# Two-step one-hot batching on the vector engine, a later slot for the hidden matmul, and a new end-of-super signal

A Trainium2 kernel in raw Bass, reviewed for correctness before it was run.

## The reference

~~~python
import numpy as np
import jax
import jax.numpy as jnp
def _softmax(x, axis=-1):
    return jax.nn.softmax(x, axis=axis)
def _gelu(x):
    return jax.nn.gelu(x, approximate=True)
def _silu(x):
    return jax.nn.silu(x)
def _sigmoid(x):
    return jax.nn.sigmoid(x)
def _layernorm(x, axis=-1, eps=1e-05):
    m = jnp.mean(x, axis=axis, keepdims=True)
    v = jnp.var(x, axis=axis, keepdims=True)
    return (x - m) / jnp.sqrt(v + eps)
def _scatter_add(tgt, idx, src, axis=0):
    return tgt.at[idx].add(src)
def _segment_sum(src, seg, n):
    return jax.ops.segment_sum(src, seg, n)
kernel_name = 'mk_gnn_resnorm_d1_gnn_r8_71a1ea'
def setup_inputs(seed: int=0):
    np.random.seed(seed)
    _w = jnp.asarray
    def _rec_inputs():
        import jax
        import jax.numpy as jnp
        _gk = jax.random.key(seed)
        x = 0.0001712 + 1 * jax.random.normal(jax.random.fold_in(_gk, 1), (12500, 16), jnp.float32)
        src = jax.random.randint(jax.random.fold_in(_gk, 2), (400000,), 0, 12500, jnp.int32)
        dst = jnp.minimum((12500 * jax.random.uniform(jax.random.fold_in(_gk, 3), (400000,)) ** 2.0).astype(jnp.int32), 99999)
        _o = jnp.argsort(dst, stable=True)
        src = src[_o]
        dst = dst[_o]
        edge_attr_13 = 2.91757e-06 + 0.999892 * jax.random.normal(jax.random.fold_in(_gk, 12), (400000, 13), jnp.float32)
        return (x, src, dst, edge_attr_13)
    x, src, dst, edge_attr_13 = _rec_inputs()
    def _L0_gnn_setup():
        import jax, jax.numpy as jnp
        import numpy as np
        N = 6250
        E = 100000
        NC = 16
        FDIM = 13
        HID = 32
        NREPEATS = 2
        def _gru_cell(x, h, w_ih, w_hh, b_ih, b_hh):
            gi = x @ w_ih.T + b_ih
            gh = h @ w_hh.T + b_hh
            i_r, i_z, i_n = jnp.split(gi, 3, axis=1)
            h_r, h_z, h_n = jnp.split(gh, 3, axis=1)
            r = jax.nn.sigmoid(i_r + h_r)
            z = jax.nn.sigmoid(i_z + h_z)
            n = jnp.tanh(i_n + r * h_n)
            return (1.0 - z) * n + z * h
        key = jax.random.key(seed)
        ks = jax.random.split(key, 10)
        hx = jax.random.normal(ks[0], (N, NC), dtype=jnp.float32)
        edgefeats = jax.random.normal(ks[1], (E, FDIM), dtype=jnp.float32)
        edge_src = jax.random.randint(ks[2], (E,), 0, N, dtype=jnp.int32)
        edge_dst = jax.random.randint(ks[3], (E,), 0, N, dtype=jnp.int32)
        fnet_w1 = jax.random.normal(ks[4], (FDIM, HID), dtype=jnp.float32) * (1.0 / np.sqrt(FDIM))
        fnet_b1 = jnp.zeros((HID,), dtype=jnp.float32)
        fnet_w2 = jax.random.normal(ks[5], (HID, NC * NC), dtype=jnp.float32) * (0.1 / np.sqrt(HID))
        fnet_b2 = jnp.zeros((NC * NC,), dtype=jnp.float32)
        gru_w_ih = jax.random.normal(ks[6], (3 * NC, NC), dtype=jnp.float32) * (1.0 / np.sqrt(NC))
        gru_w_hh = jax.random.normal(ks[7], (3 * NC, NC), dtype=jnp.float32) * (1.0 / np.sqrt(NC))
        gru_b_ih = jnp.zeros((3 * NC,), dtype=jnp.float32)
        gru_b_hh = jnp.zeros((3 * NC,), dtype=jnp.float32)
        return {'hx': hx, 'edgefeats': edgefeats, 'edge_src': edge_src, 'edge_dst': edge_dst, 'fnet_w1': fnet_w1, 'fnet_b1': fnet_b1, 'fnet_w2': fnet_w2, 'fnet_b2': fnet_b2, 'gru_w_ih': gru_w_ih, 'gru_w_hh': gru_w_hh, 'gru_b_ih': gru_b_ih, 'gru_b_hh': gru_b_hh}
    _L0_gnn_all = _L0_gnn_setup()
    _L0_gnn_in = {k: v for k, v in _L0_gnn_all.items() if k in ('fnet_w1', 'fnet_b1', 'fnet_w2', 'fnet_b2', 'gru_w_ih', 'gru_w_hh', 'gru_b_ih', 'gru_b_hh')}
    del _L0_gnn_all
    return {'x': x, 'src': src, 'dst': dst, 'edge_attr_13': edge_attr_13, 'L0_gnn_fnet_w1': _L0_gnn_in['fnet_w1'], 'L0_gnn_fnet_b1': _L0_gnn_in['fnet_b1'], 'L0_gnn_fnet_w2': _L0_gnn_in['fnet_w2'], 'L0_gnn_fnet_b2': _L0_gnn_in['fnet_b2'], 'L0_gnn_gru_w_ih': _L0_gnn_in['gru_w_ih'], 'L0_gnn_gru_w_hh': _L0_gnn_in['gru_w_hh'], 'L0_gnn_gru_b_ih': _L0_gnn_in['gru_b_ih'], 'L0_gnn_gru_b_hh': _L0_gnn_in['gru_b_hh']}
def reference(x, src, dst, edge_attr_13, L0_gnn_fnet_w1, L0_gnn_fnet_b1, L0_gnn_fnet_w2, L0_gnn_fnet_b2, L0_gnn_gru_w_ih, L0_gnn_gru_w_hh, L0_gnn_gru_b_ih, L0_gnn_gru_b_hh):
    import jax
    import jax.numpy as jnp
    def _L0_gnn_ref(hx, edgefeats, edge_src, edge_dst, fnet_w1, fnet_b1, fnet_w2, fnet_b2, gru_w_ih, gru_w_hh, gru_b_ih, gru_b_hh):
        import jax, jax.numpy as jnp
        import numpy as np
        N = 6250
        E = 100000
        NC = 16
        FDIM = 13
        HID = 32
        NREPEATS = 2
        def _gru_cell(x, h, w_ih, w_hh, b_ih, b_hh):
            gi = x @ w_ih.T + b_ih
            gh = h @ w_hh.T + b_hh
            i_r, i_z, i_n = jnp.split(gi, 3, axis=1)
            h_r, h_z, h_n = jnp.split(gh, 3, axis=1)
            r = jax.nn.sigmoid(i_r + h_r)
            z = jax.nn.sigmoid(i_z + h_z)
            n = jnp.tanh(i_n + r * h_n)
            return (1.0 - z) * n + z * h
        n_nodes, nc = hx.shape
        w = jax.nn.relu(edgefeats @ fnet_w1 + fnet_b1) @ fnet_w2 + fnet_b2
        W = w.reshape(-1, nc, nc)
        deg = jax.ops.segment_sum(jnp.ones((edge_dst.shape[0],), hx.dtype), edge_dst, num_segments=n_nodes)
        inv_deg = 1.0 / jnp.maximum(deg, 1.0)
        for _ in range(NREPEATS):
            xj = hx[edge_src]
            m = jnp.einsum('ei,eio->eo', xj, W)
            agg = jax.ops.segment_sum(m, edge_dst, num_segments=n_nodes)
            agg = agg * inv_deg[:, None]
            hx = _gru_cell(agg, hx, gru_w_ih, gru_w_hh, gru_b_ih, gru_b_hh)
        return hx
    x = _layernorm(x + _L0_gnn_ref(x, edge_attr_13, src, dst, L0_gnn_fnet_w1, L0_gnn_fnet_b1, L0_gnn_fnet_w2, L0_gnn_fnet_b2, L0_gnn_gru_w_ih, L0_gnn_gru_w_hh, L0_gnn_gru_b_ih, L0_gnn_gru_b_hh), axis=-1)
    return x
_drawn_inputs = setup_inputs
def setup_inputs(seed=0):
    import zlib
    import numpy as np
    out = dict(_drawn_inputs(seed))
    spreads = {'L0_gnn_fnet_b1': (0.0, 2.0),
     'L0_gnn_fnet_b2': (0.0, 0.1),
     'L0_gnn_gru_b_ih': (0.0, 0.1),
     'L0_gnn_gru_b_hh': (0.0, 0.1)}
    factors = {'edge_attr_13': 3.022, 'L0_gnn_fnet_w1': 3.017}
    for name, (base, spread) in spreads.items():
        noise = np.random.default_rng([zlib.crc32(name.encode()), seed]).standard_normal(out[name].shape)
        drawn = base * np.exp(spread * noise) if base else spread * noise
        out[name] = jnp.asarray(drawn.astype(out[name].dtype))
    for name, factor in factors.items():
        out[name] = (out[name] * factor).astype(out[name].dtype)
    return out
~~~

## The kernel before

This version passed the check below.

Parts that the change does not touch are left out, as marked.

~~~python
from contextlib import ExitStack
import concourse.bass as bass
from concourse import mybir
P = 128
BANK = 512
F32 = mybir.dt.float32
I32 = mybir.dt.int32
U32 = mybir.dt.uint32
ALU = mybir.AluOpType
ACT = mybir.ActivationFunctionType
AX_X = mybir.AxisListType.X
WIN = 10
SPAN = 144
XWIN = 64
TPB = 16
BPS = 4
TPS = TPB * BPS
HT = BPS * 2
HPS = TPS // HT
TSETS = 2
TQ = TPB // TSETS
STEPS_OF = HPS // TSETS
BPR = 2
GROUPS = 8
CNT = 32
SPLIT = 3
AHEAD = 2 * BPS
CHUNK = 12
LN_EPS = 1e-5
BY_PE = ((3, 3, 3, 3, 3, 3, 3, 3), (3, 3, 3, 4, 3, 3, 3, 4))
LEAD = 4
DUO = 2
DUOS = TQ // DUO
ROW32 = 32
LOOP_PAIRS = 7
GT = [max(r[k] for r in BY_PE) for k in range(HPS)]
TG = sum(GT)
SOURCES = [max(GT[k] for k in range(m, HPS, 2)) for m in range(2)]
SLOTS = max(GT)
PICKED = 2560
PARTS = 2
LOW_BITS = 12
AR = 28
KB = 4
WHOLE = 3
TAIL = 64
CUT = 320
SIDE = 64
# ... lines 49 to 53 left out
def gnn_program(nc, x, x_t, src_tiles, src_pe_rows, src_pe_cols, dst_rows, dst_tiles, ef_t, w1_diag, w2_io, w2_oi,
                gates, gate_b, mix_w, out):
    N, C = x.shape
    NSUP = dst_rows.shape[0]
    SE = TPS * P
    EFR = ef_t.shape[1]
    HA = w2_oi.shape[0]
    HID = HA - 1
    WC = C * C
    CA = C + 1
    EDGE_TILES = 3125
    NBLK = NSUP * BPS
    NR = NBLK // BPR
    TPR = TPB * BPR
    NT = NSUP * TPS
    PAIRS = NSUP // 2
    FILL_ROWS = ROW32 - DUO * WIN
    HEAD = P * WHOLE * AR
    TAIL_FULL = (N - HEAD) // AR
    ROUNDS = 2
    NS, RP, JN = 4, 98, 4
    GW = RP * JN
    GN = NS * GW
    HALF = GW // 2
    DEG_ROWS = GROUPS * NS * 2
    RJ = NS * JN
    LAST_P = (N - (GROUPS - 1) * GN - (NS - 1) * GW) // JN
    ZW = 218
# ... lines 82 to 113 left out
    table2 = nc.dram_tensor("h_rows", [GROUPS * GN, C], F32, kind="Internal").ap()
    meta_d = nc.dram_tensor("meta_d", [2, NBLK], I32, kind="Internal").ap()
    base_d = nc.dram_tensor("base_d", [NR, TPR], F32, kind="Internal").ap()
    low_d = nc.dram_tensor("low_d", [NR, BPR], F32, kind="Internal").ap()
    key_d = nc.dram_tensor("key_d", [NSUP, TG * P], I16, kind="Internal").ap()
    h_d = nc.dram_tensor("h_d", [NSUP, P, TPS * HA], F32, kind="Internal").ap()
    shift_d = nc.dram_tensor("shift_d", [TQ, NR, 2 * BPR], F32, kind="Internal").ap()
    with ExitStack() as ctx:
        def sb(name, shape, dt=F32):
            return ctx.enter_context(nc.sbuf_tensor(name, shape, dt))
        def ps(name, shape):
            return ctx.enter_context(nc.psum_tensor(name, shape, F32))
        def sem(name):
            return ctx.enter_context(nc.semaphore(name))
# ... lines 128 to 218 left out
        side_n = spare[:, PICKED:PICKED + GN]
        rows = xg[:].rearrange("p k t c -> p (k t c)")[0:RP, 0:GROUPS * RJ * C].rearrange(
            "p (g j c) -> p g j c", g=GROUPS, j=RJ)
        cent = fan[:].rearrange("p k a b c -> p (k a b c)")[0:RP, 0:GROUPS * RJ * C].rearrange(
            "p (g j c) -> p g j c", g=GROUPS, j=RJ)
        ps_all = ps("ps_all", [P, 8 * BANK])
        ps_p = [ps_all[:, b * BANK:(b + 1) * BANK] for b in (0, 1)]
        ps_h = ps_all[:, 2 * BANK:3 * BANK]
        ps_g = [ps_all[:, b * BANK:b * BANK + AR * C] for b in (3, 6, 5, 2)]
        ps_agg = ps_all[:, 4 * BANK:5 * BANK]
        ps_own = [ps_agg[:, lo:lo + BPS * DUO * CA].rearrange("p (b w) -> p b w", b=BPS)
                  for lo in (TPB * WIN, TPB * WIN + BPS * DUO * CA)]
        ps_mix = ps_all[:, 7 * BANK:8 * BANK]
        ps_x = ps_all[:, 4 * BANK:5 * BANK]
        iota_ps = ps_all[:, 7 * BANK:7 * BANK + SPAN]
        hot = ps_all[:, 7 * BANK + SPAN:7 * BANK + SPAN + 2 * HT * WIN].rearrange(
            "p (k t n) -> p k t n", k=2, n=WIN)
        R_BANK, Z_BANK, IN_BANK0, _, TR_BANK0 = (BANK * b for b in range(5))
        side_banks = [BANK * b for b in (3, 6, 5)]
        ps_inv = ps_all[:, 6 * BANK:7 * BANK]
        I_R, I_Z, I_N, H_R, H_Z, H_N = range(6)
        def rows_of(rnd):
            return CNT + 1 if rnd == 0 else 2 * C
        def side(rnd, b):
            lo = SIDE * (b % 2) if rnd == 0 else 2 * C * b
            return slice(lo, lo + rows_of(rnd))
        def ps_window(rnd, b, bank=4):
            return ps_all[side(rnd, b), bank * BANK:bank * BANK + SPAN]
        def visits(rnd):
            return BPS // 2 if rnd == 0 else 1
        def scattered(rnd, s, b):
            return (visits(0) * NSUP if rnd else 0) + s * visits(rnd) + (b // 2 + 1 if rnd == 0 else 1)
# ... lines 251 to 339 left out
        NET_LOADS = 2 + BPS
        LANES = ((0, WIN), (WIN, WIN), (2 * WIN, WIN), (3 * WIN, ROW32 - 3 * WIN))
        LANE_LOADS = len(LANES) * DUOS - 1
        GRU_LOADS = 3
        SIDES = 3 * NS
        SIDE_FROM, SIDE_EACH = 2, 2
        FILLED_NET = 1
        FILLED_TAIL = 2
        NODE_LOADS = (5, 3)
# ... lines 349 to 381 left out
        def is_first(i, par):
            return isinstance(i, int) and i == 0 and par == 0
        def is_last(i):
            return isinstance(i, int) and i == PAIRS
        def wait_pos(eng, s, value):
# ... lines 387 to 389 left out
        def _(sp):
            def loads_of_later():
# ... lines 392 to 398 left out
                sp.wait_ge(s_meta_w, 32)
                sp.dma_start(meta[0:1, 0:2 * NBLK], meta_d.rearrange("k n -> (k n)").unsqueeze(0)).then_inc(s_meta, 16)
                for q in range(DUOS):
                    for u in range(DUO):
                        lo, many = q * ROW32 + u * WIN, WIN + (FILL_ROWS if u == DUO - 1 else 0)
                        sp.dma_start(slot_of[lo:lo + many, :],
                                     shift_d[DUO * q + u].rearrange("r g -> (r g)").unsqueeze(0)
                                     .to_broadcast([many, NSUP * 2 * BPS])).then_inc(s_slot, 16)
                sp.dma_start(gate_w[:], gates).then_inc(s_gru, 16)
                sp.dma_start(bias[:], gate_b).then_inc(s_gru, 16)
                sp.dma_start(mix[:], mix_w).then_inc(s_gru, 16)
            for rnd in range(ROUNDS):
                def emit(i, par, rnd=rnd):
                    sup = 2 * i + par
                    done = rnd * NSUP + sup - 1
                    buf, _ = ring(rnd, i, par)
                    wait_pos(sp, s_super, done)
                    sp.dma_start(idx[:, buf, :], src_tiles[bass.ds(sup * P, P), :]).then_inc(s_idx[buf], 16)
                    if is_last(i) and rnd == 0:
                        sp.dma_start(h_of, x_t).then_inc(s_mh, 16)
# ... lines 419 to 421 left out
                    if rnd == 0:
                        if is_first(i, par):
                            sp.dma_start(ef[:, buf], ef_t[bass.ds(sup, 1)].rearrange("a r k e -> r (a k) e")).then_inc(
                                s_ef[buf], 16)
                        if not is_last(i):
                            wait_pos(sp, s_h, sup * HPS)
                            sp.dma_start(ef[:, 1 - buf], ef_t[bass.ds(sup + 1, 1)].rearrange("a r k e -> r (a k) e")).then_inc(
                                s_ef[1 - buf], 16)
                    if is_first(i, par) and rnd == 0:
# ... lines 431 to 444 left out
                    if not is_last(i):
# ... lines 446 to 448 left out
                        sp.dma_start(keys[:, 1 - buf, :],
                                     key_d[bass.ds(sup + 1, 1), :].to_broadcast([P, TG * P])).then_inc(
                                         s_keys[1 - buf], 16)
                    if rnd == 0 and isinstance(i, int) and i == 0 and par == 1:
# ... lines 453 to 457 left out
                    if rnd == 0 and isinstance(i, int) and i == 0 and par == 1:
                        sp.wait_ge(s_staged, 1)
                        for lo, many in ((0, SIDE), (SIDE, CNT + 1)):
                            sp.dma_start(acc_all[lo:lo + many, :].rearrange("a (n w) -> a n w", w=ZW),
                                         agg_t[0:many, 1].rearrange("a b c -> a (b c)")[:, 0:ZW].unsqueeze(1)
                                         .to_broadcast([many, (N + SPAN) // ZW, ZW])).then_inc(s_acc, 16)
                    if rnd > 0:
                        if is_first(i, par):
# ... lines 466 to 470 left out
                        sp.dma_start(h_sb[:, buf].rearrange("p t k -> p (t k)"),
                                     h_d[bass.ds(sup, 1)].rearrange("a p w -> p (a w)")).then_inc(s_h_in[buf], 16)
                    if is_first(i, par) and rnd > 0:
                        sp.wait_ge(s_g, pe_total(rnd))
# ... lines 475 to 482 left out
                if rnd == 0:
# ... lines 484 to 487 left out
                    for m in range(2):
                        row = SIDE * m + CNT
                        sp.dma_start(deg_two[:, m], acc_all[row:row + 1, 0:GROUPS * GN].rearrange("a (r w) -> a r w", w=HALF)
                                     ).then_inc(s_deg, 16)
            sp.wait_ge(s_super, ROUNDS * NSUP - 1)
            sp.wait_ge(s_p, (ROUNDS * NSUP - 1) * HPS)
            for c in range(NS):
# ... lines 495 to 503 left out
        def _(pool):
            pool.iota(lane[0:WIN, :], [[1, 1]], base=0, channel_multiplier=1,
                      allow_small_or_imprecise_dtypes=True).then_inc(s_iota, 1)
            pool.iota(iota[:], [[1, SPAN]], base=0, channel_multiplier=0,
                      allow_small_or_imprecise_dtypes=True).then_inc(s_iota, 1)
            pool.iota(neg_key[:, 0:WHOLE], [[-AR, WHOLE]], base=0, channel_multiplier=-AR * WHOLE,
                      allow_small_or_imprecise_dtypes=True).then_inc(s_iota, 1)
            pool.iota(neg_key[0:TAIL, WHOLE:KB], [[0, 1]], base=-HEAD, channel_multiplier=-AR,
                      allow_small_or_imprecise_dtypes=True).then_inc(s_iota, 1)
            pool.wait_ge(s_iota, 4)
            pool.iota(neg_key[TAIL:P, WHOLE:KB], [[0, 1]], base=-HEAD, channel_multiplier=-AR,
                      allow_small_or_imprecise_dtypes=True).then_inc(s_iota, 1)
            pool.wait_ge(s_iota, 5)
            pool.memset(ident[:], 0.0)
# ... lines 518 to 520 left out
            for rnd in range(ROUNDS):
# ... lines 522 to 524 left out
                def emit(i, par, rnd=rnd, rows_of=rows_of):
                    sup = 2 * i + par
                    buf, use = ring(rnd, i, par)
                    pool.wait_ge(s_idx[buf], 16 * use)
                    wait_pos(pool, s_super, rnd * NSUP + sup - 1)
                    for k in range(HPS):
                        if not (rnd == 0 and isinstance(i, int) and i == 0):
# ... lines 532 to 545 left out
                if rnd < ROUNDS - 1:
                    for c in range(NS):
                        pool.wait_ge(s_norm, NS * rnd + c + 1)
                        nodes = acc_all[:, 0:GROUPS * GN].rearrange("a (g n) -> a g n", g=GROUPS)[:, :, c * GW:(c + 1) * GW]
                        pool.memset(nodes, 0.0).then_inc(s_zero, 1)
                    pool.memset(acc_all[:, GROUPS * GN:N + SPAN], 0.0).then_inc(s_zero, 1)
        @block.scalar
        def _(act):
# ... lines 554 to 562 left out
            def relu(sup, buf, k):
                act.wait_ge(s_h, sup * HPS + k + 1)
                act.activation(h_sb[:, buf, k * HT:(k + 1) * HT, :].rearrange("p t k -> p (t k)"),
                               ps_h[:, 0:HT * HA], ACT.Relu).then_inc(s_relu, 1)
            def keep_products(sup, k):
                act.wait_ge(s_p, sup * HPS + k + 1)
                act.copy(pev[:, :, 2 * k:2 * k + 2, :].rearrange("p i u n -> p u i n"),
                         ps_p[k % 2][:, 0:2 * C * WIN].rearrange("p (u i n) -> p u i n", u=2, i=C)).then_inc(s_pev, 1)
            def keep_agg(sup):
                act.wait_ge(s_agg, sup + 1)
                act.copy(agg_sb[:].rearrange("p j q w -> p (j q) w")[:, :, 0:DUO * WIN],
                         ps_agg[:, 0:TPB * WIN].rearrange("p (q w) -> p q w", w=DUO * WIN)).then_inc(s_agg_sb, 1)
            def keep_turned(sup, buf):
                act.wait_ge(s_turn, sup + 1)
# ... lines 577 to 579 left out
            def src_hots(rnd, i, par, s, k):
# ... lines 581 to 592 left out
                hot_of = src_hot[k % 2][:, :, 0:some * P]
                act.activation(hot_of, hot_of.bitcast(F32), ACT.Relu, bias=1.0, scale=-1.0).then_inc(s_src_hot, some)
            def keep_sides(rnd, k):
                for m in range((k - SIDE_FROM) * SIDE_EACH, (k - SIDE_FROM + 1) * SIDE_EACH):
                    act.wait_ge(s_side, SIDES * rnd + m + 1)
                    act.copy(side_kept(m), ps_all[:, side_banks[m % 3]:side_banks[m % 3] + GW]).then_inc(s_side_kept, 1)
            def pack(rnd, c):
                act.wait_ge(s_mixed, rnd * NS + c + 1)
# ... lines 601 to 618 left out
            act.dma_start(base_b, base_d.rearrange("r t -> (r t)").unsqueeze(0)
                          .to_broadcast([P, NT])).then_inc(s_base_b, 16)
            act.dma_start(low_b, low_d.rearrange("r t -> (r t)").unsqueeze(0)
                          .to_broadcast([P, NBLK])).then_inc(s_base_b, 16)
            for k in range(4, HPS):
                relu(0, 0, k)
# ... lines 625 to 679 left out
        def _(pe):
            pe.wait_ge(s_net, 16 * NET_LOADS)
            def hidden(rnd, i, par, sup, k):
                buf, use = ring(rnd, i, par)
                if k == 0:
                    pe.wait_ge(s_ef[buf], 16 * use)
                wait_pos(pe, s_relu, sup * HPS + k)
                pe.matmul(ps_h[:, 0:HT * HA], ef[:, buf, k, :], w1_sb[:],
                          start=True, stop=True).then_inc(s_h, 1)
            def gather_rows(rnd, s, k):
                for j, (n, _, _) in enumerate(pe_tiles(rnd, k)):
# ... lines 691 to 699 left out
                    last = pe.matmul(ps_g[j], src_hot[k % 2][:, WHOLE, j * P:(j + 1) * P], tail_part,
                                     start=False, stop=True)
                    last.then_inc(s_g, 1)
            def products(sup, buf, k):
                pe.wait_ge(s_fan, sup * HPS + k + 1)
                wait_pos(pe, s_pev, sup * HPS + k - 1)
                for u in range(2):
                    for b in range(BPS):
                        last = pe.matmul(
                            ps_p[k % 2][b * HID:(b + 1) * HID, u * C * WIN:(u + 1) * C * WIN],
                            h_sb[:, buf, k * HT + u * BPS + b, 0:HID],
                            fan[:, k % 2, u * BPS + b].rearrange("p i n -> p (i n)"), start=True, stop=True)
                last.then_inc(s_p, 1)
            def own_sums(rnd, sup, buf, j):
                ca = CA if rnd == 0 else C
                pe.wait_ge(s_hot_sb, sup * HPS + (j + 1) * STEPS_OF)
                wait_pos(pe, s_sums, TSETS * sup + j - 1)
                tiles = xg[:, buf].rearrange("p (j q u b) c -> p j b q u c", j=TSETS, q=DUOS, u=DUO)
                for b in range(BPS):
                    for q in range(DUOS):
                        last = pe.matmul(ps_own[j][q * ROW32:(q + 1) * ROW32, b, 0:DUO * ca], hot_sb[:, j, b, q, :],
                                         tiles[:, j, b, q, :, 0:ca], start=True, stop=True)
                last.then_inc(s_own, 1)
            def aggregate(sup):
                pe.wait_ge(s_pev, (sup + 1) * HPS)
                for i in range(C):
                    lo = (i % 2) * BPS * C
                    last = pe.matmul(ps_agg[lo:lo + BPS * C, 0:TPB * WIN], w2s[:, i, :],
                                     pev[:, i].rearrange("p t n -> p (t n)"), start=(i < 2), stop=(i >= C - 2))
                last.then_inc(s_agg, 1)
            def turn(sup):
                for j in range(TSETS):
                    last = pe.matmul(ps_agg[:, j * BPS * C:(j + 1) * BPS * C],
                                     agg_sb[:, j].rearrange("p q w -> p (q w)"), fold[:], start=True, stop=True)
                last.then_inc(s_turn, 1)
            def scatter(rnd, sup, buf, pair, bank=4):
# ... lines 736 to 763 left out
            sums_x = pe.alloc_register("sums_x")
            pe.reg_mov(sums_x, 0)
            for rnd in range(ROUNDS):
                if rnd > 0:
                    pe.wait_ge(s_rows, NS * rnd)
                def emit(i, par, rnd=rnd):
                    s = 2 * i + par
                    sup = rnd * NSUP + s
                    buf, _ = ring(rnd, i, par)
                    if rnd == 0:
                        pe.wait_ge(s_relu, (sup + 1) * HPS)
                    else:
                        pe.wait_ge(s_h_in[buf], 16 * (i + 1))
                    for k in range(HPS):
                        products(sup, buf, k)
                        if rnd == 0 and not is_last(i):
                            hidden(rnd, i + par, 1 - par, sup + 1, k)
                        if not is_first(i, par):
                            if k == 0:
                                pe.wait_ge(s_super, sup)
                                own_sums(rnd, sup - 1, 1 - buf, 1)
                                aggregate(sup - 1)
                            if k == 2:
                                pe.wait_ge(s_sums, TSETS * sup)
                                turn(sup - 1)
                            if k - 4 in range(visits(rnd)):
                                scatter(rnd, sup - 1, 1 - buf, k - 4)
                        if k == 6:
                            if not is_first(i, par):
                                pe.wait_ge(s_add, sup * BPS)
                            own_sums(rnd, sup, buf, 0)
                        if not is_last(i):
                            if is_first(i, par) and k == 0:
                                pe.wait_ge(s_parts, rnd + 1)
                            gather_rows(rnd, s + 1, k)
                        elif k >= SIDE_FROM:
                            side_gates(rnd, k)
                    if is_first(i, par) and rnd == 0:
                        pe.wait_ge(s_more, 1)
                    more = pe.value_load(meta[0:1, bass.ds(s + 2 * NBLK, 1)],
                                         min_val=0, max_val=N // XWIN + 1)
                    with pe.If(more > 0):
                        with pe.Fori(0, BPS) as b:
                            n_x = pe.value_load(meta[0:1, bass.ds(s * BPS + b + NBLK, 1)],
                                                min_val=0, max_val=N // XWIN + 1)
                            with pe.If(n_x > 0):
                                with pe.Fori(0, TPB):
                                    pe.reg_add(tiles_x, tiles_x, 1)
                                    pe.wait_ge(s_stage_x, tiles_x)
                                    pe.matmul(ps_x[0:HA, 0:P], h_x[:], ident[:],
                                              start=True, stop=True).then_inc(s_turn_x, 1)
                                    pe.wait_ge(s_ht_x, tiles_x)
                                    pe.matmul(ps_x[:, P:P + WC], h_xt[:], w2_sb[:],
                                              start=True, stop=True).then_inc(s_w_x, 1)
                                    with pe.Fori(0, n_x):
                                        pe.reg_add(sums_x, sums_x, 1)
                                        pe.wait_ge(s_hot_x, sums_x)
                                        pe.matmul(ps_x[0:CNT + 1, P + WC:P + WC + XWIN], msg_x[:], hot_x[:],
                                                  start=True, stop=True).then_inc(s_sum_x, 1)
                for_supers(pe, emit, LOOP_PAIRS)
                last_sup, (last_buf, _) = rnd * NSUP + NSUP - 1, ring(rnd, PAIRS, 0)
                pe.wait_ge(s_super, last_sup + 1)
                own_sums(rnd, last_sup, last_buf, 1)
                aggregate(last_sup)
# ... lines 828 to 888 left out
        def _(dve):
# ... lines 890 to 894 left out
            dve.memset(w2s[:], 0.0)
            dve.drain().then_inc(s_fill, 1)
            dve.memset(tail_f[0], 0.0)
            dve.drain().then_inc(s_fill, 1)
            dve.memset(eps[:], LN_EPS)
            dve.memset(msg_x[:, 0:CNT], 0.0)
# ... lines 901 to 934 left out
            link(dve.tensor_tensor(base[:], lo_hi[:, 0, :], base[:], ALU.subtract))
            dve.drain().then_inc(s_base, 1)
            dve.tensor_copy(perm[:].rearrange("s q (b j) -> s b j q", j=TSETS),
                            shift[:].rearrange("s (b j q) -> s b j q", b=BPR, j=TSETS))
# ... lines 939 to 950 left out
            dve.wait_ge(s_tab, 10)
            dve.drain().then_inc(s_tab, 1)
            def split_nodes(rnd):
                dve.wait_ge(s_node, 16 * sum(NODE_LOADS[:rnd + 1]))
# ... lines 955 to 965 left out
                for lo in range(0, AR * C, CUT):
# ... lines 967 to 970 left out
                    link(dve.tensor_tensor(tail_part[TAIL:P, lo:hi], whole[TAIL:P], upper[TAIL:P], ALU.subtract))
                dve.drain().then_inc(s_parts, 1)
            split_nodes(0)
            dve.wait_ge(s_dst, 16)
# ... lines 975 to 1003 left out
                dve.wait_ge(s_lane, 16 * LANE_LOADS)
                link(dve.tensor_scalar(slot_of[:], slot_of[:], lane[:, 0:1], None, ALU.add))
            dve.wait_ge(s_iota, 2)
            dve.wait_ge(s_ident, 1)
            by_duo = ident[:].rearrange("p (q w) -> p q w", w=ROW32)[:, :, 0:DUO * WIN].rearrange("p q (u n) -> p u q n", u=DUO)
            in_duo = spread_of[:].rearrange("p (u q) -> p u q", u=DUO)
            link(dve.tensor_reduce(in_duo, by_duo, AX_X, ALU.add))
            dve.tensor_reduce(mask[:], in_duo, AX_X, ALU.add)
            dve.tensor_tensor(fold[:], ident[:, 0:BPS * C], ident[:, BPS * C:2 * BPS * C], ALU.add)
            link(dve.tensor_copy(iota_ps, iota[:]))
            tiles_x = dve.alloc_register("tiles_x")
            dve.reg_mov(tiles_x, 0)
            sums_x = dve.alloc_register("sums_x")
            dve.reg_mov(sums_x, 0)
            start_x = dve.alloc_register("start_x")
            near = iota_ps[:, 0:WIN].unsqueeze(1).to_broadcast([P, HT, WIN])
            def one_hot(rnd, s, k):
                wait_pos(dve, s_hot_sb, (rnd * NSUP + s) * HPS + (k - 1))
                dve.tensor_tensor(hot[:, k % 2], near,
                                  rel[:, bass.ds(s * TPS + k * HT, HT)].unsqueeze(2).to_broadcast([P, HT, WIN]),
                                  ALU.is_equal).then_inc(s_hot, 1)
            def spread(rnd, i, par, sup, k):
                buf, _ = ring(rnd, i, par)
                dve.wait_ge(s_hot, sup * HPS + k + 1)
                wait_pos(dve, s_p, sup * HPS + k - 1)
                dve.wait_ge(s_xg[buf][k], landed(rnd, i, par, k))
                if not is_first(i, par):
                    dve.wait_ge(s_xg_pe, pe_count(rnd, 2 * i + par, sum(BY_PE[rnd][:k + 1])))
                dve.tensor_tensor(fan[:, k % 2],
                                  xg[:, buf, k * HT:(k + 1) * HT, 0:C].unsqueeze(3).to_broadcast([P, HT, C, WIN]),
                                  hot[:, k % 2].unsqueeze(2).to_broadcast([P, HT, C, WIN]),
                                  ALU.mult).then_inc(s_fan, 1)
            def keep_hot(k):
                dve.tensor_copy(hot_sb[:, k // STEPS_OF, :, k % STEPS_OF, 0:DUO * WIN].rearrange("p b (u n) -> p u b n", u=DUO),
                                hot[:, k % 2].rearrange("p (u b) n -> p u b n", u=2)).then_inc(s_hot_sb, 1)
            def keep_own(rnd, sup, buf, j):
                ca = CA if rnd == 0 else C
                mine = agg_t[:, buf].rearrange("p (b j) c -> p j b c", j=TSETS)[:, j, :, C:C + ca]
                first, second = (ps_own[j][:, :, u * ca:(u + 1) * ca] for u in range(DUO))
                dve.wait_ge(s_own, TSETS * sup + j + 1)
                if j == TSETS - 1:
                    dve.wait_ge(s_agg_sb, sup + 1)
                dve.tensor_scalar(mine, first, mask[:, 0:1], None, ALU.mult).then_inc(s_own_first, 1)
                dve.wait_ge(s_own_first, TSETS * sup + j + 1)
                dve.scalar_tensor_tensor(out=mine, in0=second, scalar=mask[:, 1:2], in1=mine, op0=ALU.mult,
                                         op1=ALU.add).then_inc(s_sums, 1)
            def rows_hot(rnd, s):
                wait_pos(dve, s_picked, pe_count(rnd, s, 0))
                dve.tensor_tensor(at_hot[:], iota_ps[:, 0:AR].unsqueeze(1).to_broadcast([P, TG, AR]),
                                  at_pe[:, bass.ds(s * TG, TG)].unsqueeze(2).to_broadcast([P, TG, AR]),
                                  ALU.is_equal).then_inc(s_at_hot, 1)
            def pick_rows(rnd, s, k, js):
# ... lines 1056 to 1069 left out
            def places(rnd, s):
                wait_pos(dve, s_sc, scattered(rnd, s, 0) - 1)
                dve.tensor_tensor(place[:], iota_ps.unsqueeze(1).to_broadcast([P, 2 * BPS, SPAN]),
                                  slot_of[:, bass.ds(s * 2 * BPS, 2 * BPS)].unsqueeze(2).to_broadcast(
                                      [P, 2 * BPS, SPAN]),
                                  ALU.is_equal).then_inc(s_place, 1)
            def add_windows(rnd, s, sup, pair):
                for b in (2 * pair, 2 * pair + 1):
                    start = dve.value_load(meta[0:1, bass.ds(s * BPS + b, 1)], min_val=0, max_val=N)
                    if b % 2 == 0:
                        dve.wait_ge(s_sc, scattered(rnd, s, b))
                    wait_pos(dve, s_add, sup * BPS + b)
                    window = acc_all[side(rnd, b), bass.ds(start, SPAN)]
                    dve.tensor_tensor(window, window, ps_window(rnd, b), ALU.add).then_inc(s_add, 1)
            for rnd in range(ROUNDS):
                if rnd > 0:
                    dve.wait_ge(s_zero, (NS + 1) * rnd)
                    link(dve.tensor_copy(iota_ps, iota[:]))
                one_hot(rnd, 0, 0)
                def emit(i, par, rnd=rnd):
                    s = 2 * i + par
                    sup = rnd * NSUP + s
                    buf, _ = ring(rnd, i, par)
                    for k in range(HPS):
                        spread(rnd, i, par, sup, k)
                        if k + 1 < HPS:
                            one_hot(rnd, s, k + 1)
                        elif not is_last(i):
                            one_hot(rnd, s + 1, 0)
                        keep_hot(k)
                        if k in (5, 6) and not is_first(i, par):
                            add_windows(rnd, s - 1, sup - 1, k - 5)
                        if k == 7:
                            keep_own(rnd, sup, buf, 0)
                        if k > 0:
                            if not is_last(i):
                                pick_rows(rnd, s + 1, k - 1, (0, 1))
                        elif not is_first(i, par):
                            pick_rows(rnd, s, HPS - 1, (0, 1))
                        if k == 1 and not is_first(i, par):
                            keep_own(rnd, sup - 1, 1 - buf, 1)
                        if k > 0:
                            if not is_last(i):
                                pick_rows(rnd, s + 1, k - 1, (2, 3))
                                keep_rows(rnd, s + 1, 1 - buf, k - 1)
                        elif not is_first(i, par):
                            pick_rows(rnd, s, HPS - 1, (2, 3))
                            keep_rows(rnd, s, buf, HPS - 1)
# ... lines 1118 to 1135 left out
                    with dve.If(more > 0):
# ... lines 1137 to 1143 left out
                        with dve.Fori(0, BPS) as b:
                            n_x = dve.value_load(meta[0:1, bass.ds(s * BPS + b + NBLK, 1)],
                                                 min_val=0, max_val=N // XWIN + 1)
                            with dve.If(n_x > 0):
                                start = dve.value_load(meta[0:1, bass.ds(s * BPS + b, 1)],
                                                       min_val=0, max_val=N)
                                with dve.Fori(0, TPB) as t:
# ... lines 1151 to 1155 left out
                                    dve.tensor_copy(rel_x[:], rel[:, bass.ds(s * TPS + (t * BPS + b), 1)])
                                    dve.drain().then_inc(s_stage_x, 1)
                                    dve.wait_ge(s_turn_x, tiles_x)
                                    dve.tensor_copy(h_xt[:], ps_x[0:HA, 0:P])
                                    dve.drain().then_inc(s_ht_x, 1)
                                    dve.wait_ge(s_w_x, tiles_x)
                                    dve.tensor_tensor(
# ... lines 1163 to 1165 left out
                                    dve.tensor_reduce(msg_x[:, 0:C], prod_x[:], AX_X, ALU.add)
                                    dve.drain()
                                    dve.reg_mov(start_x, start)
                                    with dve.Fori(0, n_x):
                                        dve.tensor_scalar(rel_x[:], rel_x[:], -float(XWIN), None, ALU.add)
                                        dve.drain()
                                        dve.tensor_tensor(hot_x[:], iota[:, 0:XWIN],
                                                          rel_x[:].to_broadcast([P, XWIN]), ALU.is_equal)
                                        dve.drain().then_inc(s_hot_x, 1)
                                        dve.reg_add(sums_x, sums_x, 1)
                                        dve.wait_ge(s_sum_x, sums_x)
                                        at_x = dve.snap(start_x, min_val=0, max_val=N)
                                        window = acc_all[0:rows_of(rnd), bass.ds(at_x, XWIN)]
                                        dve.tensor_tensor(window, window,
                                                          ps_x[0:rows_of(rnd), P + WC:P + WC + XWIN], ALU.add)
                                        dve.drain()
                                        dve.reg_add(start_x, start_x, XWIN)
                    dve.drain().then_inc(s_super, 1)
                for_supers(dve, emit, LOOP_PAIRS)
                if rnd == 0:
                    dve.wait_ge(s_h, NSUP * HPS)
                if rnd == ROUNDS - 1:
                    dve.wait_ge(s_xrows, 16 * 2 * NS)
                    link(dve.tensor_reduce(stat[:, 0], xrows, AX_X, ALU.add))
                    link(dve.tensor_scalar(stat[:, 0], stat[:, 0], 1.0 / C, None, ALU.mult))
                    dve.tensor_tensor(xrows, xrows, stat[:, 0].unsqueeze(3).to_broadcast([RP, GROUPS, RJ, C]),
                                      ALU.subtract)
                last, (last_buf, _) = rnd * NSUP + NSUP - 1, ring(rnd, PAIRS, 0)
                places(rnd, NSUP - 1)
                keep_own(rnd, last, last_buf, 1)
                starts = [dve.value_load(meta[0:1, (NSUP - 1) * BPS + b:(NSUP - 1) * BPS + b + 1], min_val=0,
                                         max_val=N) for b in range(BPS)]
                for b in range(BPS):
# ... lines 1199 to 1202 left out
                    dve.tensor_tensor(window, window, ps_window(rnd, b, 6 if rnd == 0 and b >= 2 else 4),
                                      ALU.add).then_inc(s_add, 1)
                dve.drain().then_inc(s_end, 1)
                def mean(c):
                    mean_of = m_of[:, c * GW:(c + 1) * GW]
# ... lines 1208 to 1215 left out
                def before_n(c):
# ... lines 1217 to 1219 left out
                    link(dve.scalar_tensor_tensor(out=t, in0=of_step(side_n, c), scalar=bias[:, 5:6], in1=r,
                                                  op0=ALU.add, op1=ALU.mult))
                    dve.tensor_tensor(t, t, ps_all[:, in_bank(c):in_bank(c) + GW], ALU.add).then_inc(s_pre, 1)
                def new_h(c):
                    t, z, n, h = rz_q[:, c % 2, 0], rz_q[:, c % 2, 1], t_q[:, c % 2], h_of[:, c * GW:(c + 1) * GW]
# ... lines 1225 to 1275 left out
def kernel(x, src, dst, edge_attr_13, L0_gnn_fnet_w1, L0_gnn_fnet_b1, L0_gnn_fnet_w2, L0_gnn_fnet_b2,
# ... lines 1277 to 1282 left out
    N, C = x.shape
    E, FD = edge_attr_13.shape
    HID = L0_gnn_fnet_w1.shape[1]
    HA = HID + 1
    SE = TPS * P
    NSUP = -(-E // SE)
# ... lines 1289 to 1316 left out
    arrays = {
# ... lines 1318 to 1329 left out
        "gate_b": lay(np.tile(np.concatenate([np.asarray(b).reshape(3, C) for b in
# ... lines 1331 to 1334 left out
    aps = {k: nc.dram_tensor("in_" + k, a.shape, mybir.dt.from_np(a.dtype), kind="ExternalInput").ap()
           for k, a in arrays.items()}
    out = nc.dram_tensor("out_0", (N, C), F32, kind="ExternalOutput").ap()
# ... lines 1338 to 1341 left out
~~~

## The change

The one-hot window masks are now built and copied out two steps at a time, in a four-deep PSUM ring. This halves the number of vector instructions spent on them and halves the counts on `s_hot` and `s_hot_sb`. On the tensor engine the next super's `hidden` matmul moves behind the own sums, aggregation, turn and scatter, so the work other engines wait for goes out first. The vector engine's drain at the end of each super becomes a wait for that super's last `spread` and a bare increment of `s_super`, so its pipeline need not empty.

~~~diff
--- before.py
+++ after.py
@@ -230,10 +230,10 @@
                   for lo in (TPB * WIN, TPB * WIN + BPS * DUO * CA)]
         ps_mix = ps_all[:, 7 * BANK:8 * BANK]
         ps_x = ps_all[:, 4 * BANK:5 * BANK]
         iota_ps = ps_all[:, 7 * BANK:7 * BANK + SPAN]
-        hot = ps_all[:, 7 * BANK + SPAN:7 * BANK + SPAN + 2 * HT * WIN].rearrange(
-            "p (k t n) -> p k t n", k=2, n=WIN)
+        hot = ps_all[:, 7 * BANK + SPAN:7 * BANK + SPAN + 4 * HT * WIN].rearrange(
+            "p (k t n) -> p k t n", k=4, n=WIN)
         R_BANK, Z_BANK, IN_BANK0, _, TR_BANK0 = (BANK * b for b in range(5))
         side_banks = [BANK * b for b in (3, 6, 5)]
         ps_inv = ps_all[:, 6 * BANK:7 * BANK]
         I_R, I_Z, I_N, H_R, H_Z, H_N = range(6)
@@ -711,9 +711,9 @@
                             fan[:, k % 2, u * BPS + b].rearrange("p i n -> p (i n)"), start=True, stop=True)
                 last.then_inc(s_p, 1)
             def own_sums(rnd, sup, buf, j):
                 ca = CA if rnd == 0 else C
-                pe.wait_ge(s_hot_sb, sup * HPS + (j + 1) * STEPS_OF)
+                pe.wait_ge(s_hot_sb, sup * (HPS // 2) + (j + 1) * STEPS_OF // 2)
                 wait_pos(pe, s_sums, TSETS * sup + j - 1)
                 tiles = xg[:, buf].rearrange("p (j q u b) c -> p j b q u c", j=TSETS, q=DUOS, u=DUO)
                 for b in range(BPS):
                     for q in range(DUOS):
@@ -775,10 +775,8 @@
                     else:
                         pe.wait_ge(s_h_in[buf], 16 * (i + 1))
                     for k in range(HPS):
                         products(sup, buf, k)
-                        if rnd == 0 and not is_last(i):
-                            hidden(rnd, i + par, 1 - par, sup + 1, k)
                         if not is_first(i, par):
                             if k == 0:
                                 pe.wait_ge(s_super, sup)
                                 own_sums(rnd, sup - 1, 1 - buf, 1)
@@ -791,8 +789,10 @@
                         if k == 6:
                             if not is_first(i, par):
                                 pe.wait_ge(s_add, sup * BPS)
                             own_sums(rnd, sup, buf, 0)
+                        if rnd == 0 and not is_last(i):
+                            hidden(rnd, i + par, 1 - par, sup + 1, k)
                         if not is_last(i):
                             if is_first(i, par) and k == 0:
                                 pe.wait_ge(s_parts, rnd + 1)
                             gather_rows(rnd, s + 1, k)
@@ -1015,28 +1015,33 @@
             dve.reg_mov(tiles_x, 0)
             sums_x = dve.alloc_register("sums_x")
             dve.reg_mov(sums_x, 0)
             start_x = dve.alloc_register("start_x")
-            near = iota_ps[:, 0:WIN].unsqueeze(1).to_broadcast([P, HT, WIN])
-            def one_hot(rnd, s, k):
-                wait_pos(dve, s_hot_sb, (rnd * NSUP + s) * HPS + (k - 1))
-                dve.tensor_tensor(hot[:, k % 2], near,
-                                  rel[:, bass.ds(s * TPS + k * HT, HT)].unsqueeze(2).to_broadcast([P, HT, WIN]),
+            near = iota_ps[:, 0:WIN].unsqueeze(1).to_broadcast([P, 2 * HT, WIN])
+            def hot_of(d):
+                return hot[:, 2 * (d % 2):2 * (d % 2) + 2].rearrange("p k t n -> p (k t) n")
+            def one_hots(rnd, s, d):
+                wait_pos(dve, s_hot_sb, (rnd * NSUP + s) * (HPS // 2) + (d - 1))
+                dve.tensor_tensor(hot_of(d), near,
+                                  rel[:, bass.ds(s * TPS + 2 * d * HT, 2 * HT)].unsqueeze(2).to_broadcast(
+                                      [P, 2 * HT, WIN]),
                                   ALU.is_equal).then_inc(s_hot, 1)
             def spread(rnd, i, par, sup, k):
                 buf, _ = ring(rnd, i, par)
-                dve.wait_ge(s_hot, sup * HPS + k + 1)
+                dve.wait_ge(s_hot, sup * (HPS // 2) + k // 2 + 1)
                 wait_pos(dve, s_p, sup * HPS + k - 1)
                 dve.wait_ge(s_xg[buf][k], landed(rnd, i, par, k))
                 if not is_first(i, par):
                     dve.wait_ge(s_xg_pe, pe_count(rnd, 2 * i + par, sum(BY_PE[rnd][:k + 1])))
                 dve.tensor_tensor(fan[:, k % 2],
                                   xg[:, buf, k * HT:(k + 1) * HT, 0:C].unsqueeze(3).to_broadcast([P, HT, C, WIN]),
-                                  hot[:, k % 2].unsqueeze(2).to_broadcast([P, HT, C, WIN]),
+                                  hot[:, k % 4].unsqueeze(2).to_broadcast([P, HT, C, WIN]),
                                   ALU.mult).then_inc(s_fan, 1)
-            def keep_hot(k):
-                dve.tensor_copy(hot_sb[:, k // STEPS_OF, :, k % STEPS_OF, 0:DUO * WIN].rearrange("p b (u n) -> p u b n", u=DUO),
-                                hot[:, k % 2].rearrange("p (u b) n -> p u b n", u=2)).then_inc(s_hot_sb, 1)
+            def keep_hots(d):
+                first = 2 * (d % 2)
+                dve.tensor_copy(hot_sb[:, d // 2, :, first:first + 2, 0:DUO * WIN].rearrange(
+                                    "p b q (u n) -> p q u b n", u=DUO),
+                                hot_of(d).rearrange("p (q u b) n -> p q u b n", q=2, u=2)).then_inc(s_hot_sb, 1)
             def keep_own(rnd, sup, buf, j):
                 ca = CA if rnd == 0 else C
                 mine = agg_t[:, buf].rearrange("p (b j) c -> p j b c", j=TSETS)[:, j, :, C:C + ca]
                 first, second = (ps_own[j][:, :, u * ca:(u + 1) * ca] for u in range(DUO))
@@ -1084,20 +1089,21 @@
             for rnd in range(ROUNDS):
                 if rnd > 0:
                     dve.wait_ge(s_zero, (NS + 1) * rnd)
                     link(dve.tensor_copy(iota_ps, iota[:]))
-                one_hot(rnd, 0, 0)
+                one_hots(rnd, 0, 0)
                 def emit(i, par, rnd=rnd):
                     s = 2 * i + par
                     sup = rnd * NSUP + s
                     buf, _ = ring(rnd, i, par)
                     for k in range(HPS):
                         spread(rnd, i, par, sup, k)
-                        if k + 1 < HPS:
-                            one_hot(rnd, s, k + 1)
+                        if k % 2 == 0:
+                            keep_hots(k // 2)
+                        elif k + 1 < HPS:
+                            one_hots(rnd, s, (k + 1) // 2)
                         elif not is_last(i):
-                            one_hot(rnd, s + 1, 0)
-                        keep_hot(k)
+                            one_hots(rnd, s + 1, 0)
                         if k in (5, 6) and not is_first(i, par):
                             add_windows(rnd, s - 1, sup - 1, k - 5)
                         if k == 7:
                             keep_own(rnd, sup, buf, 0)
@@ -1179,9 +1185,10 @@
                                         dve.tensor_tensor(window, window,
                                                           ps_x[0:rows_of(rnd), P + WC:P + WC + XWIN], ALU.add)
                                         dve.drain()
                                         dve.reg_add(start_x, start_x, XWIN)
-                    dve.drain().then_inc(s_super, 1)
+                    dve.wait_ge(s_fan, (sup + 1) * HPS)
+                    dve.nop(nofuse=True).then_inc(s_super, 1)
                 for_supers(dve, emit, LOOP_PAIRS)
                 if rnd == 0:
                     dve.wait_ge(s_h, NSUP * HPS)
                 if rnd == ROUNDS - 1:
~~~

## The check

The check is the build for the chip, then a run in the instruction-level simulator with its race detector on. The run must end, and the outputs must be finite and agree with the reference within bounds. The ways it can end:

A. it passes
B. a data race: two accesses to the same memory (SBUF, PSUM or DRAM) that nothing orders, a PSUM bank conflict among them
C. a semaphore race: a wait that different increments can meet, or an increment or clear that is not ordered with a wait and can change what the wait sees
D. deadlock or hang: instructions wait on each other for ever, whether the build finds the cycle, the simulator stops, or the run times out
E. NaN or inf turns up in an output or on the way
F. wrong values: finite, but they differ from the reference by more than the check allows
G. a read of memory that was never written or still holds another tile's data, or an access out of bounds
H. the build refuses the kernel: no space, an operand or instruction that the hardware rules do not allow, or a check of the builder such as low-precision accumulation
I. the chip stops the program with an error

## The review, before the run

**PSUM space.** `hot` now covers columns 144 to 464 of bank 7 (144 + 4·8·10), inside 512. During the supers the visible code has only the vector engine in that bank. `ps_mix` overlapped `iota_ps` and `hot` before, and the waits at the round boundary are unchanged.

**Indices.** `hot[:, k % 4]` equals slot `2*(d % 2) + k % 2` for `d = k // 2`. `hot_sb[:, d // 2, :, first:first + 2]` matches the old `k // STEPS_OF`, `k % STEPS_OF`. The last `rel` slice ends at 48·64 + 48 + 16 = 3136 = NT. Safe.

**`s_hot`.** There is one increment before the loop, then increments at k = 1, 3, 5 and 7, with none at k = 7 of the last super. That is 4 per super. `spread` waits for `sup*4 + k//2 + 1`, which is right in both rounds.

**`s_hot_sb`.** `own_sums` waits for `sup*4 + 2` or `sup*4 + 4`, and `keep_hots` runs at k = 0, 2, 4 and 6. `one_hots(d)` waits for `keep_hots(d-2)`. The odd `spread` that read the same slot is covered because a later `spread` waits on `s_p`. Safe.

**`hot_sb` reuse.** `keep_own(..., 0)` at k = 7 and `keep_own(..., 1)` at k = 1 wait on `s_own` before the next super rewrites each half. Safe.

**Operand shape.** The `keep_hots` destination `p q u b n` has four free dimensions that do not merge. A four-dimensional pattern should suit a copy. `one_hots` and `spread` stay within three. Small risk.

**Moved `hidden`.** ACT's `relu(sup+1, k)` now depends on the tensor waits ahead of `hidden`.
- At k = 0, `aggregate` needs `keep_products(sup-1, 7)`.
- At k = 2, `turn` needs `keep_agg`. The old chain already forced `keep_agg` before `relu` of step 2.
- At k = 4, `scatter` presumably needs `keep_turned`. If ACT runs that after `relu` of step 4, there is a cycle.

ACT's order is not shown, so a modest deadlock risk remains.

**`s_super`, the place that deserves the least trust.** The drain covered every vector instruction of the super. Now `dve.wait_ge(s_fan, (sup + 1) * HPS)` covers only work up to `spread(7)`. The Trainium skill's PSUM page says that an increment on a nop does not show that earlier engine instructions have completed.

After `spread(7)` comes `keep_own(rnd, sup, buf, 0)`. Its first instruction is closed by the `s_own_first` wait. Its second, the `scalar_tensor_tensor`, reads `ps_own[0]` in bank 4 and signals only `s_sums`, taking it to `2*sup + 1`.

When the overflow branch is not taken, the tensor engine's next bank 4 write is `own_sums(sup, ..., 1)`, guarded by `s_super`. Its own wait, `wait_pos(pe, s_sums, TSETS * sup + j - 1)`, asks only for `2*sup`, one short of that read. `ps_own[1]` has different columns but the same bank and partitions. The PSUM page counts that as a collision. The old code respects the same rule with `pe.wait_ge(s_add, sup * BPS)` before `own_sums(..., 0)`.

For ordinary supers, `pick_rows` and `keep_rows` follow `keep_own`. If `keep_rows` waits on `s_picked`, as its data dependency suggests, the earlier read has completed by then.

The last super, `i == PAIRS` (sup 48 of the round), skips both. After `keep_own` the visible code has only the `more` test, the already met `s_fan` wait and the nop. The drains inside `If(more > 0)` run only when that branch is taken. The tensor engine then passes `pe.wait_ge(s_super, last_sup + 1)` and issues `own_sums(rnd, last_sup, last_buf, 1)`. No visible line orders that write after the second `keep_own` read.

**Other `s_super` users.** Gathers into `xg` need the spreads, and `s_fan` covers them. The overflow branch ends in its own drains.

**Numerics.** The values are unchanged.

Chances: A 33%, B 50%, C 2%, D 7%, E 0.5%, F 2%, G 1%, H 4%, I 0.5%.

Forecast: B

## The result

The version failed with a data race.

~~~text
PsumBankConflict: PSUM bank conflict (core 0): PE WRITE(ps_all) and the earlier DVE READ(ps_all) both use PSUM bank 4, partitions 0-31, and nothing orders them: the earlier instruction is DVE instruction #2936 and engine PE is only synchronized with DVE instructions through #2935. Two engines may not access one 2048-byte PSUM bank within the same 32-partition quadrant at the same time, reads included and whether or not their bytes overlap (here partitions 0-127 on DVE and 0-31 on PE): the bank is one single-ported RAM per partition and the hardware does not arbitrate. On trn2 the NEFF runs to completion and NRT reports TRAINIUM_NC_ERROR_TYPE_PSUM_COLLISION (NRT_EXEC_COMPLETED_WITH_ERR, code 1004), a colliding read can return corrupted data and a colliding Activation or DVE write is mostly dropped; measured for every pairing of a PE write, an Activation read or write and a DVE read or write in one block, clean across quadrants and across banks. Order the two with a semaphore wait, or put them on different banks. (neuron-cc's scheduler fences such pairs, in a pass concourse does not run; Tile serializes the accesses to each PSUM bank.)
Prior Instruction I-34303 : DVE TensorScalarPtr wait:S[s_own_first]>=97 out=[dt.float32@agg_t_set+16:[[528, 128], [66, 4], [1, 17]]] in=[dt.float32@ps_all_set+2225:[[4096, 128], [34, 4], [1, 17]], dt.float32@mask_set+1:[[2, 128], [1, 1]], dt.float32@agg_t_set+16:[[528, 128], [66, 4], [1, 17]]] op0=AluOpType.mult reverse0=False op1=AluOpType.add reverse1=False apply_transpose=False is_tensor_scalar_addr=False is_scalar_tensor_tensor=True is_tensor_tensor_scan=False negate_second_output=False  update:S[s_sums]++1
Current Instruction I-13727 :  PE Matmult wait:S[s_sums]>=96 out=[dt.float32@ps_all_set+2344:[[4096, 32], [1, 34]]] in=[dt.float32@xg_set+544:[[2176, 128], [68, 2], [1, 17]], dt.float32@hot_sb_set+512:[[1024, 128], [1, 32]]] start_tensor_calc=True stop_tensor_calc=True tile_size=(128, 32) tile_position=(0, 0) 
~~~

## The repair

A later version passed the same check. Against the failing version:

~~~diff
--- before.py
+++ after.py
@@ -707,19 +707,19 @@
                     for b in range(BPS):
                         last = pe.matmul(
                             ps_p[k % 2][b * HID:(b + 1) * HID, u * C * WIN:(u + 1) * C * WIN],
                             h_sb[:, buf, k * HT + u * BPS + b, 0:HID],
                             fan[:, k % 2, u * BPS + b].rearrange("p i n -> p (i n)"), start=True, stop=True)
                 last.then_inc(s_p, 1)
             def own_sums(rnd, sup, buf, j):
                 ca = CA if rnd == 0 else C
                 pe.wait_ge(s_hot_sb, sup * (HPS // 2) + (j + 1) * STEPS_OF // 2)
-                wait_pos(pe, s_sums, TSETS * sup + j - 1)
+                wait_pos(pe, s_sums, TSETS * sup + j)
                 tiles = xg[:, buf].rearrange("p (j q u b) c -> p j b q u c", j=TSETS, q=DUOS, u=DUO)
                 for b in range(BPS):
                     for q in range(DUOS):
                         last = pe.matmul(ps_own[j][q * ROW32:(q + 1) * ROW32, b, 0:DUO * ca], hot_sb[:, j, b, q, :],
                                          tiles[:, j, b, q, :, 0:ca], start=True, stop=True)
                 last.then_inc(s_own, 1)
             def aggregate(sup):
                 pe.wait_ge(s_pev, (sup + 1) * HPS)
                 for i in range(C):
~~~

## Why

The fault is the new end-of-super signal on the vector engine, together with a wait on the tensor engine that is one count short.

The message's numbers place both instructions. `ps_agg` starts at column 4·512 = 2048. `ps_own[0]` starts at 2048 + 160 = 2208, and `ps_own[1]` starts 4·2·17 = 136 columns later, at 2344.

- **The DVE read** is at `ps_all_set+2225`, which is 2208 + 17, the `second` half of `ps_own[0]`. Its wait `S[s_own_first]>=97` equals `TSETS * sup + j + 1` for sup = 48, j = 0. So it is the `scalar_tensor_tensor` of `keep_own(rnd, sup, buf, 0)` in super 48.
- **The PE write** is at `ps_all_set+2344`, the start of `ps_own[1]`. Its wait `S[s_sums]>=96` equals `TSETS * sup + j - 1` for sup = 48, j = 1. So it is the first matmul of `own_sums(rnd, last_sup, last_buf, 1)` after the loop.

With 400000 edges and 8192 per super there are 49 supers, so super 48 is the last one of round 0.

The vector engine's order there is as follows.

1. At k = 7, `keep_own` issues its `tensor_scalar`, then the `scalar_tensor_tensor`, which raises `s_sums` from 96 to 97 when it completes.
2. The wait `dve.wait_ge(s_fan, (sup + 1) * HPS)` needs only the eighth `spread`, which comes before `keep_own`.
3. `dve.nop(nofuse=True).then_inc(s_super, 1)` then fires, whether or not the `scalar_tensor_tensor` has finished.

The tensor engine passes `pe.wait_ge(s_super, last_sup + 1)` and finds `s_sums` at 96 already. It then writes bank 4 while the read may still be running. The phrase "only synchronized with DVE instructions through #2935" fits this: #2936 itself waits on `s_own_first`, so the nop behind it implies the `tensor_scalar` but not #2936. That #2935 is that `tensor_scalar` is inferred.

The old `dve.drain().then_inc(s_super, 1)` waited for the read. The short wait was already there, and the drain covered it.

**The repair** changes `TSETS * sup + j - 1` to `TSETS * sup + j`. For super 48 and j = 1 the wait becomes 97, the increment that the reading instruction itself makes on completion. This is a real order between the two accesses, so it cures the pair. The nop stays.

The wait adds no cycle here. That increment comes from `keep_own(..., 0)`, whose `s_own` wait is met by `own_sums(..., 0)`, which the tensor engine issued earlier. The `s_super` increment that the tensor engine has already waited for stands behind `keep_own(..., 0)` in the vector engine's order.

For j = 0 the wait rises from 2·sup − 1 to 2·sup. The reported pair does not need that.

The four-slot `hot` ring, the halved `s_hot` and `s_hot_sb` counts and the moved `hidden` are unchanged in the repaired version, which passed. They have nothing to do with this failure.

The evidence does not settle what orders the same pair in ordinary supers. No such super was reported before super 48; the later `pick_rows` and `keep_rows` are a likely cover. The last super of round 1 has the same visible gap, but the message reports only the pair in round 0.

## On a chip

Yes, if the two accesses overlap in time: the tool message and the Trainium skill's PSUM page both say that a tensor-engine write and a vector-engine read in one bank and quadrant raise `PSUM_COLLISION`, that the run completes with status 1004, and that the read can return wrong data. Here that would spoil the own sums of the last super. How often the two would overlap on a chip is not run.

## The review in hindsight

The forecast was right, and so was the place. The deciding step was to ask what the removed drain had covered beyond the spreads, and then to put numbers on the remaining guard: the read takes `s_sums` to `2*sup + 1`, while `wait_pos(pe, s_sums, TSETS * sup + j - 1)` asks only for `2*sup`.

The review also saw that `ps_own[0]` and `ps_own[1]` share bank 4, so different columns do not make them safe. It picked out the last super, where `pick_rows` and `keep_rows` are skipped, and named the super, the read and the write that the tool later printed. The pair in the message is exactly that one, with waits of 97 and 96.

Its explanation of why ordinary supers are safe rested on a presumed `s_picked` wait in `keep_rows`; it said so, and the run neither confirms nor refutes it.

## What to carry to other kernels

When a drain that carries a semaphore is replaced by a wait on one earlier result plus a nop, list every engine instruction issued after that result: the nop by itself does not show that any of them has completed. For each one, find the later accesses to the memory it reads or writes, overwrites included, and check the count of the wait in front of each against the increment that instruction makes. In PSUM do this by bank and quadrant, not by columns. Check the last trip separately, because skipped work there may have been the only thing ordering the pair.
